# A change to a kernel

A Trainium2 kernel in raw Bass. Each change is traced through the code before it is run; then its result is given, and at the end why.

## The inputs

From the reference program:

~~~python
kernel_name = 'mk_pixart_seq_d4_seqx_r4_d05e4d'
~~~

The reference program's inputs, by name, type and shape:

~~~text
x: float32 [2, 1024, 256]
ctx_1024: float32 [2, 64, 256]
cond_1024: float32 [2, 256]
L0_xcond_Wq: float32 [256, 256]
L0_xcond_bq: float32 [256]
L0_xcond_Wkv: float32 [256, 512]
L0_xcond_bkv: float32 [512]
L0_xcond_Wp: float32 [256, 256]
L0_xcond_bp: float32 [256]
L0_xcond_Wss_q: float32 [256, 512]
L0_xcond_bss_q: float32 [512]
L0_xcond_Wss_kv: float32 [256, 512]
L0_xcond_bss_kv: float32 [512]
L1_xcond_ln_gamma: float32 [256]
L1_xcond_ln_beta: float32 [256]
L1_xcond_Wq: float32 [256, 256]
L1_xcond_Wk: float32 [256, 256]
L1_xcond_Wv: float32 [256, 256]
L1_xcond_router_W: float32 [768, 3]
L1_xcond_router_b: float32 [3]
L1_xcond_e_w1: float32 [3, 768, 512]
L1_xcond_e_b1: float32 [3, 512]
L1_xcond_e_w2: float32 [3, 512, 256]
L1_xcond_e_b2: float32 [3, 256]
L1_xcond_gate_w1: float32 [768, 256]
L1_xcond_gate_b1: float32 [256]
L1_xcond_gate_w2: float32 [256, 256]
L1_xcond_gate_b2: float32 [256]
L1_xcond_out_w: float32 [256, 256]
L1_xcond_out_b: float32 [256]
L2_xcond_W_mod: float32 [256, 1536]
L2_xcond_b_mod: float32 [1536]
L2_xcond_W_qkv: float32 [256, 768]
L2_xcond_b_qkv: float32 [768]
L2_xcond_W_proj: float32 [256, 256]
L2_xcond_b_proj: float32 [256]
L2_xcond_W_qc: float32 [256, 256]
L2_xcond_b_qc: float32 [256]
L2_xcond_W_kvc: float32 [256, 512]
L2_xcond_b_kvc: float32 [512]
L2_xcond_W_cproj: float32 [256, 256]
L2_xcond_b_cproj: float32 [256]
L2_xcond_W_mlp1: float32 [256, 1024]
L2_xcond_b_mlp1: float32 [1024]
L2_xcond_W_mlp2: float32 [1024, 256]
L2_xcond_b_mlp2: float32 [256]
L3_xcond_w_ada: float32 [256, 2304]
L3_xcond_b_ada: float32 [2304]
L3_xcond_w_qkv: float32 [256, 768]
L3_xcond_b_qkv: float32 [768]
L3_xcond_w_so: float32 [256, 256]
L3_xcond_b_so: float32 [256]
L3_xcond_w_q: float32 [256, 256]
L3_xcond_b_q: float32 [256]
L3_xcond_w_kv: float32 [256, 512]
L3_xcond_b_kv: float32 [512]
L3_xcond_w_co: float32 [256, 256]
L3_xcond_b_co: float32 [256]
L3_xcond_w_m1: float32 [256, 2048]
L3_xcond_b_m1: float32 [2048]
L3_xcond_w_m2: float32 [1024, 256]
L3_xcond_b_m2: float32 [256]
~~~

## The kernel

This version passes the check below. Parts that the changes do not touch are left out, as marked.

~~~python
from contextlib import ExitStack
import numpy as np
import concourse.bass as bass
import concourse.mybir as mybir
F32 = mybir.dt.float32
F32R = mybir.dt.float32r
ALU = mybir.AluOpType
ACT = mybir.ActivationFunctionType
X = mybir.AxisListType.X
P = 128
D = 256
KC = D // P
B = 2
L = 1024
T = L // P
NB = 2
TB = T // NB
BLK = TB * P
H = 16
HD = D // H
HC = P // HD
S = 64
SHIFT = 64
E = 3
RH = 512
MC = E * RH // P
HID = 1024
NC_HID = HID // P
TOPK = 16
VS = HD + 1
QK_SCALE = float(HD) ** -0.5
L1_SCALE = float(D) ** -0.5
EPS5, EPS6 = 1e-5, 1e-6
LOWEST = -3.4028234663852886e38
M_SC_Q, M_SH_Q, M_SC_KV, M_SH_KV = 0, 2, 4, 6
M_SH_A, M_SC_A, M_G_A, M_SH_M, M_SC_M, M_G_M = 8, 10, 12, 14, 16, 18
M3_SH_SA, M3_SC_SA, M3_G_SA, M3_SH_CA, M3_SC_CA, M3_G_CA, M3_SH_ML, M3_SC_ML, M3_G_ML = range(20, 38, 2)
N_MOD = 38
M_BG = 38
GATED = (M_G_A, M_G_M, M3_G_SA, M3_G_CA, M3_G_ML)
SCALES = (M_SC_Q, M_SC_KV, M_SC_A, M_SC_M, M3_SC_SA, M3_SC_CA, M3_SC_ML)
M_HB = 48
N_MC = 62
C_BQ0, C_BP0, C_BK0, C_GAMMA, C_BETA, C_GB2, C_OUTB = range(62, 76, 2)
C_BQ2, C_BK2, C_BQC, C_BKC, C_BCP, C_BM1 = 76, 78, 80, 82, 84, 86
C_BQ3, C_BK3, C_BQ3C, C_BK3C, C_BM13 = 94, 96, 98, 100, 102
C_COND, C_B2 = 118, 122
N_COL = 128
N_LN, N_Q, N_RES = 8, 3, 8
N_HT = 2 * N_LN + 2
NP = H // 2
N_RING = 2 + H * T + NP
N_KEY = 4 * T * NP + 2 * NP
KA = 3 * HD + 2
N_SPR = 12 * 16
N_FIRST = N_SPR + 2 * 16
# ... lines 57 to 63 stand in the diff
N_POOL3 = 5
N_DVE3 = NB * NC_HID - N_POOL3
YT_ORDER = {1: 0, 4: 1, 7: 2}
N_ROW = 8
R_G_A, R_G_SA, R_G_CA, R_BP0, R_B_A, R_BCP, R_B_SA, R_B_CA = range(N_ROW)
def turns_before(m):
    return sum(2 * T * p + T * half + 9 < m for p in range(NP) for half in range(2))
TAIL = UNITS - LEAD
TAIL_KEY = 2 * TAIL + turns_before(UNITS)
def key_entries(p, half):
    return 2 * max(0, 2 * T * p + T * half + 10 - LEAD) + 2 * p + half + 1
def key_bank(n):
    k = n - TAIL_KEY
    spare = [4 + (TAIL_KEY + i + 2) % 3 for i in range(3)] + [1, 3]
    return 4 + (n + 2) % 3 if k < 0 else spare[k % 5]
def bursts_of(n):
    u = n % (2 * T)
    if n < 4 or u == 4:
        return ()
    return {5: (n - 5,), 6: (n - 5,), 7: (n - 5, n - 4)}.get(u, (n - 4,))
def bursts_at_end(n):
    first = (NP - 1) * T
    return {2 * first + 2: (first - 1,), 2 * first + 4: (), 2 * first + 6: (first, first + 1)}.get(n, (n // 2 - 2,))
def build(nc, out, g):
    es = ExitStack()
    with es:
        base = (nc.sbuf_base + 63) // 64 * 64
        top = [base]
        def at(name, shape, dt, offset):
            return nc.alloc_sbuf_tensor_at(name, shape, dt, offset=offset)
        def keep(name, shape, dt=F32):
            size = int(np.prod(shape[1:])) * 4
            o = top[0]
            top[0] = o + (size + 31) // 32 * 32
            return at(name, shape, dt, o)
        def region(size):
            o = top[0]
# ... lines 101 to 140 left out
        mxT = keep("mxT", [2 * T, 2, P], F32R)
        filler = keep("filler", [P, BLK], F32R)
        row_of = keep("row_of", [P, B * N_ROW], F32R)
        row_hl = keep("row_hl", [P, D], F32R)
# ... lines 145 to 147 left out
        RA = region(40 * 1024 + 64)
# ... lines 149 to 221 left out
        qx = at("qx", [P, 4, L], F32R, RA)
# ... lines 223 to 247 left out
        ps = es.enter_context(nc.psum_tensor("ps", [P, 8, 512], F32))
# ... lines 249 to 271 left out
        ot_turned, passed = sem("ot_turned"), sem("passed")
        fill_ld, spread_ld, mrow_ld = sem("fill_ld"), [sem(f"spread_ld{i}") for i in range(3)], [sem("mrow_ld0"), sem("mrow_ld1")]
# ... lines 274 to 280 left out
        v_done, v_ready, v2_clear = sem("v_done"), sem("v_ready"), sem("v2_clear")
        ring_ready, ring_read, hi_ready, lo_ready, full_done, full_ready = (sem(n) for n in (
            "ring_ready", "ring_read", "hi_ready", "lo_ready", "full_done", "full_ready"))
        st_ready, st_read, pv2_done, acc_read, mt_ready = (sem(n) for n in (
            "st_ready", "st_read", "pv2_done", "acc_read", "mt_ready"))
# ... lines 286 to 289 left out
        gates_spread, gates_ready, gates_in = sem("gates_spread"), sem("gates_ready"), sem("gates_in")
# ... lines 291 to 316 left out
        def load_constants(eng):
            for tile, name in ((parity, "c_parity"), (head_mask, "c_head_mask"), (ones_ctx, "c_ones_ctx")):
                eng.dma_start(tile[:, :], g[name]).then_inc(consts_ld, 16)
            for i, name in enumerate(("L0_xcond_bkv", "L2_xcond_b_kvc", "L3_xcond_b_kv")):
                eng.dma_start(s_vb[:, i, :], g[name][D:2 * D].unsqueeze(0).broadcast_to([P, D])).then_inc(consts_ld, 16)
            for tile, name, a, z in ((vb2, "L2_xcond_b_qkv", 2 * D, 3 * D), (vb3, "L3_xcond_b_qkv", 2 * D, 3 * D),
                                     (rb, "L1_xcond_router_b", 0, E)):
                eng.dma_start(tile[:, :], g[name][a:z].unsqueeze(0).broadcast_to([P, z - a])).then_inc(consts_ld, 16)
# ... lines 325 to 331 left out
        def _(sp):
# ... lines 333 to 336 left out
                xb, o = g["x"][b, :, :], TB * ((2 * b + k) % 3)
                if k == 0:
                    sp.dma_start(x[:, o:o + TB, :], xb[SHIFT:SHIFT + BLK, :].rearrange("(t p) d -> p t d", p=P)).then_inc(x_ld[b][0], 16)
                else:
                    sp.dma_start(x[:, o:o + TB - 1, :], xb[SHIFT + BLK:L - SHIFT, :].rearrange("(t p) d -> p t d", p=P)).then_inc(x_ld[b][1], 16)
                    sp.dma_start(x[0:SHIFT, o + TB - 1, :], xb[L - SHIFT:L, :]).then_inc(x_ld[b][1], 16)
                    sp.dma_start(x[SHIFT:P, o + TB - 1, :], xb[0:SHIFT, :]).then_inc(x_ld[b][1], 16)
            load_x(0, 0)
            load_x(0, 1)
            for e in range(E):
                sp.dma_start(s_an[:, e, :, :], rows(g["L1_xcond_e_w1"][e, 2 * D:3 * D, :])).then_inc(s_an_ld, 16)
            sp.dma_start(s_gan[:, :, :], rows(g["L1_xcond_gate_w1"][2 * D:3 * D, :])).then_inc(s_an_ld, 16)
            sp.dma_start(s_ran[:, :, :], rows(g["L1_xcond_router_W"][2 * D:3 * D, :])).then_inc(s_an_ld, 16)
            for e in range(E):
                sp.dma_start(s_ev[:, e, :, :], rows(g["L1_xcond_e_w1"][e, D:2 * D, :])).then_inc(s_ev_ld, 16)
            sp.dma_start(s_gev[:, :, :], rows(g["L1_xcond_gate_w1"][D:2 * D, :])).then_inc(s_ev_ld, 16)
            sp.dma_start(s_rev[:, :, :], rows(g["L1_xcond_router_W"][D:2 * D, :])).then_inc(s_ev_ld, 16)
            def load_ra():
                for tile, name in ((wq0, "L0_xcond_Wq"), (wp0, "L0_xcond_Wp")):
                    sp.dma_start(tile[:, :, :], rows(g[name])).then_inc(wq_ld, 16)
                for tile, name in ((wg2, "L1_xcond_gate_w2"), (wout, "L1_xcond_out_w")):
                    sp.dma_start(tile[:, :, :], rows(g[name])).then_inc(ra_ld, 16)
                sp.dma_start(wqk2[:, :, :], rows(g["L2_xcond_W_qkv"][:, 0:2 * D])).then_inc(ra_ld, 16)
                sp.dma_start(wv2[:, :, :], rows(g["L2_xcond_W_qkv"][:, 2 * D:3 * D])).then_inc(ra_ld, 16)
                for e in range(E):
                    sp.dma_start(w1[:, e, :, :], rows(g["L1_xcond_e_w1"][e, 0:D, :])).then_inc(ra_ld, 16)
                sp.dma_start(wg1[:, :, :], rows(g["L1_xcond_gate_w1"][0:D, :])).then_inc(ra_ld, 16)
                sp.dma_start(w2[:, :, :], g["L1_xcond_e_w2"].rearrange("e (k p) n -> p (e k) n", p=P)).then_inc(ra_ld, 16)
            load_ra()
            load_x(1, 0)
            sp.wait_ge(set_act, 7)
            sp.dma_start(vw2[S:2 * S, 0, :], vw2[0:S, 0, :]).then_inc(ev_doubled, 16)
            sp.dma_start(vw2[0:S, 1, :], vw2[S:2 * S, 1, :]).then_inc(ev_doubled, 16)
            for b in range(B):
                sp.wait_ge(w2_done, b * 2 * MC + 2 * MC)
                sp.wait_ge(re_done, b * 2 * E + 2 * E)
                for tile, name in ((wproj, "L2_xcond_W_proj"), (wqc, "L2_xcond_W_qc"), (wcp, "L2_xcond_W_cproj"),
# ... lines 374 to 379 stand in the diff
                sp.dma_start(w3b[:, :, :], rows(g["L3_xcond_w_m2"])).then_inc(rc2_ld, 16)
                if b + 1 < B:
                    sp.wait_ge(w32_done, b * NB * NC_HID + NC_HID)
                    load_ra()
                ob, o0, o1 = out[b, :, :], TB * (2 * b % 3), TB * ((2 * b + 1) % 3)
                sp.wait_ge(x_final, b * NB + 1)
                sp.dma_start(ob[SHIFT:SHIFT + BLK, :].rearrange("(t p) d -> p t d", p=P), x[:, o0:o0 + TB, :]).then_inc(out_stored[0], 16)
                if b + 1 < B:
                    sp.wait_ge(out_stored[0], b * 16 + 16)
                    load_x(b + 1, 1)
                sp.wait_ge(x_final, b * NB + 2)
                sp.dma_start(ob[SHIFT + BLK:L - SHIFT, :].rearrange("(t p) d -> p t d", p=P), x[:, o1:o1 + TB - 1, :]).then_inc(out_stored[1], 16)
                sp.dma_start(ob[L - SHIFT:L, :], x[0:SHIFT, o1 + TB - 1, :]).then_inc(out_stored[1], 16)
                sp.dma_start(ob[0:SHIFT, :], x[SHIFT:P, o1 + TB - 1, :]).then_inc(out_stored[1], 16)
            sp.wait_ge(out_stored[0], B * 16)
            sp.wait_ge(out_stored[1], B * 48)
        @block.tensor
        def _(pe):
            def linear(bank, w, m, src, each=None):
                for c in range(KC):
                    if each is not None:
                        pe.wait_ge(each[0], each[1] + c + 1)
                    ins = pe.matmul(ps[:, bank, :], w[:, c, m * P:(m + 1) * P], src[:, c, :],
                                    start=c == 0, stop=c == KC - 1)
                return ins
            pe.wait_ge(ident_ld, 16)
            pe.wait_ge(set_dve, 1)
            for v in range(3):
                for c in range(KC):
                    ins = pe.transpose(ps[:, 1 + v, c * P:(c + 1) * P], s_xh[:, v, c * P:(c + 1) * P], ident[:, :])
            ins.then_inc(set_pe, 1)
            pe.wait_ge(s_q_ld, 16)
            for i in range(KC):
                for j in range(KC):
                    ins = pe.transpose(ps[:, 6, (j * KC + i) * P:(j * KC + i + 1) * P], s_q1[:, i, j * P:(j + 1) * P], ident[:, :])
            ins.then_inc(set_pe, 1)
            pe.wait_ge(rows_ld[0], 12 * 16)
# ... lines 417 to 506 left out
            for b in range(B):
# ... lines 508 to 533 left out
                def projection(row, k, w, src, bank, sources):
                    column = row_of[:, N_ROW * b + row:N_ROW * b + row + 1].broadcast_to([P, P])
                    for j in range(TB // 2):
                        if j == 0 and sources[0] is not None:
                            pe.wait_ge(*sources[0])
                        pe.matmul(ps[:, bank + j, :], column, row_hl[:, :].unsqueeze(1).broadcast_to([P, 2, D]), start=True, stop=False)
# ... lines 540 to 661 left out
                def turn_evidence(k):
                    pe.wait_ge(p1_ready, b * NB + k + 1)
                    pe.sem_inc(passed, 1)
# ... lines 665 to 684 left out
                def turn_logits(k):
# ... lines 686 to 688 left out
                    pe.sem_inc(passed, 1)
# ... lines 690 to 810 left out
                pe.wait_ge(v_ready, b * 3 + 1)
                linear(2, wqk2, KC, hT[:, 0]).then_inc(full_done, 1)
                def full_step(j, cols=slice(0, BLK)):
                    qk, k, c = j // 2 % 2, j // 4, j % 2
                    ins = pe.matmul(ps[:, (7, 6, 7, 6)[j // 2], cols], wqk2[:, c, (qk * KC + 1) * P:(qk * KC + 2) * P], hT[:, k, c, cols],
                                    start=c == 0 and cols.start == 0, stop=c == KC - 1 and cols.stop == BLK)
                    if c == KC - 1 and cols.stop == BLK:
                        ins.then_inc(full_done, 1)
                full_step(0)
                full_step(1)
                ln(2, 1)
                full_step(2)
# ... lines 823 to 830 left out
                def take_key():
                    n = keys[0]
                    keys[0] += 1
                    if n < TAIL_KEY + 3:
                        if n >= 3:
                            pe.wait_ge(st_read, b * N_KEY + n - 2)
                    elif n < TAIL_KEY + 5:
                        pe.wait_ge(ring_read, b * N_RING + uses[0])
                    else:
                        pe.wait_ge(st_read, b * N_KEY + n - 4)
                    return key_bank(n)
                def query_scores(p, u):
                    bank = take()
                    if p == 0:
                        for e in range(2):
                            r, t, half = slice(64 * e, 64 * e + 3 * HD), u // T * TB + u % TB, u % T // TB
                            ins = pe.matmul(ps[:, bank + e, :], qx[r, 0, t * P:(t + 1) * P], kx[r, 0, half * 512:(half + 1) * 512],
                                            start=True, stop=True)
                    else:
                        e, t = 1 - u % 2, u // 2
                        r = slice(64 * e, 64 * e + 3 * HD)
                        for half in range(2):
                            ins = pe.matmul(ps[:, bank + half, :], qx[r, p % 4, t * P:(t + 1) * P], kx[r, p % 4, half * 512:(half + 1) * 512],
                                            start=True, stop=True)
                    ins.then_inc(ring_ready, 1)
                def turn_maxima(p, half):
                    bank = take_key()
                    pe.wait_ge(mt_ready, b * 2 * NP + 2 * p + half + 1)
                    pe.transpose(ps[0:2 * T, bank, 0:P], mhl[:, p % 2, half, :, :, :].rearrange("p e i t -> p (e i t)").bitcast(F32), ident[:, :]).then_inc(st_ready, 1)
                def key_scores(p, u, i):
                    half, e, kc = u // T, u % 2, 2 * (u % T // 2) + i
# ... lines 862 to 864 left out
                    pe.matmul(ps[:, bank, :], kx[r, p % 4, kc * P:(kc + 1) * P], qx[r, p % 4, half * 512:(half + 1) * 512],
                              start=True, stop=True).then_inc(st_ready, 1)
                def weigh_values(w, i):
                    p, half, kc = w // T, w % T // TB, 2 * (w % TB) + i
                    pe.wait_ge(st_read, b * N_KEY + entry_of[2 * w + 1])
                    if w == 2 and i == 0:
                        pe.wait_ge(v_ready, b * 3 + 3)
                    if kc == 0 and half == 0 and p >= 1:
                        pe.wait_ge(acc_read, b * NP + p)
                    for e in range(2):
                        weights = pt[:, (2 * w + e) % 8, i * BLK:(i + 1) * BLK].rearrange("p (j a c) -> p j a c", a=2, c=P)
                        for part in range(2):
                            o = 32 * (2 * e + part)
                            ins = pe.matmul(ps[o:o + 32, 7, half * 2 * P:(half + 1) * 2 * P], v2[:, kc, VS * (2 * p + e):VS * (2 * p + e) + 32],
                                            weights[:, :, part, :], start=kc == 0 and half == 0, stop=kc == T - 1 and half == 1)
                    if i == 1:
                        ins.then_inc(pv2_done, 1)
                def finish(p):
                    bank = take()
                    pe.wait_ge(acc_read, b * NP + p + 1)
                    for j in range(TB):
                        ins = pe.transpose(ps[:, bank, j * P:(j + 1) * P], accS[:, p % 2, j * P:(j + 1) * P], ident[:, :])
                    ins.then_inc(ring_ready, 1)
                linear(take() + 1, wqk2, KC, hT[:, 1], (hT_ready, b * 2 * N_HT + 10)).then_inc(ring_ready, 1)
                linear(take() + 1, wqk2, 0, hT[:, 1]).then_inc(ring_ready, 1)
                full_step(3)
                values(1, (0,))
                pe.wait_ge(v2_clear, b + 1)
                first = N_SPR // 2
                loads = {1: 3 * b * N_SPR + N_SPR, 2: 2 * b * N_SPR + N_SPR, 3: b * (first + 2 * N_SPR) + first + N_SPR, 4: 3 * b * N_SPR + 2 * N_SPR,
                         5: 2 * b * N_SPR + 2 * N_SPR, 6: b * (first + 2 * N_SPR) + first + 2 * N_SPR, 7: 3 * b * N_SPR + 3 * N_SPR}
                for n in range(-LEAD, TAIL):
                    (p, u), m = divmod(n, 2 * T), n + LEAD
                    q, at_m = divmod(m, 2 * T)
                    if n >= 0:
                        if n == 0:
                            pe.wait_ge(gates_ready, b + 1)
                        elif n == 1:
                            pe.wait_ge(full_ready, b * 4 + 4)
                        elif n == 6 * T:
                            pe.wait_ge(fill_ld, b * N_FILL + N_FILL)
                        if u % T == 0:
                            pe.wait_ge(mrow_ld[u // T], (b * NP + p + 1) * N_MROW)
                        key_scores(p, u, 0)
                    if m == 0:
                        pe.wait_ge(first_ld, b * N_FIRST + N_FIRST)
                    elif m == TB:
                        pe.wait_ge(fill_ld, b * N_FILL + N_SPR // 2)
                    elif m == T:
                        pe.wait_ge(spread_ld[0], b * (first + 2 * N_SPR) + first)
                    elif m == 9:
                        pe.wait_ge(full_ready, b * 4 + 2)
                        turn_maxima(0, 0)
                    elif at_m == 0:
                        pe.wait_ge(spread_ld[q % 3], loads[q])
                    query_scores(q, at_m)
                    left, right = slice(0, 2 * P), slice(2 * P, BLK)
                    if m < 6:
# ... lines 923 to 953 stand in the diff
                    if at_m == 9 and 1 <= q < NP:
                        turn_maxima(q, 0)
                    elif at_m == 1 and 1 <= q <= NP:
                        turn_maxima(q - 1, 1)
                    if u == 13 and p >= 1:
                        finish(p - 1)
                for n in range(TAIL, UNITS, 2):
                    p, u = divmod(n, 2 * T)
                    if u % T == 0:
                        pe.wait_ge(mrow_ld[u // T], (b * NP + p + 1) * N_MROW)
                    for i in range(2):
                        for j in range(2):
                            key_scores(p, u + j, i)
                    for w in bursts_at_end(n):
                        for i in range(2):
                            weigh_values(w, i)
                    if n == TAIL:
                        turn_maxima(NP - 1, 1)
                    if u == 12:
                        finish(p - 1)
                for w in (UNITS // 2 - 2, UNITS // 2 - 1):
                    for i in range(2):
                        weigh_values(w, i)
                finish(NP - 1)
                assert uses == [N_RING] and keys == [N_KEY]
                for k in range(NB):
                    pe.wait_ge(ring_read, b * N_RING + N_RING)
                    for c in range(KC):
                        for t in range(TB):
                            ins = pe.transpose(ps[:, 4 * k + c, t * P:(t + 1) * P], xhat[:, TB * k + t, c * P:(c + 1) * P], ident[:, :])
                        ins.then_inc(ot_turned, 1)
                pe.wait_ge(rc1_ld, b * 9 * 16 + 9 * 16)
                pe.wait_ge(gates_in, b * 3 + 3)
                h0 = b * 2 * N_HT + 12
                projection(R_B_A, 0, wproj, hT, 2, (None, (hT_ready, h0 + 1), (hT_ready, h0 + 2)))
                projection(R_B_A, 1, wproj, hT, 6, (None, (hT_ready, h0 + 3), (hT_ready, h0 + 4)))
                context_attention(1, 3, 8, wqc, 3, wcp)
# ... lines 991 to 1065 left out
                def window_scores(u):
# ... lines 1067 to 1074 left out
                    for odd in range(2):
# ... lines 1076 to 1078 left out
                        for r in range(4):
                            rows = slice(32 * r, 32 * r + 32)
                            ins = pe.matmul(ps[:, 4 + r, odd * P:(odd + 1) * P], minus_max[rows, c, odd * S:odd * S + 1].broadcast_to([32, P]), maxW[rows, k, o:o + P], start=False, stop=True)
# ... lines 1082 to 1152 left out
                def top_turn(t):
# ... lines 1154 to 1156 left out
                    for half in range(2):
                        if half and t:
                            pe.wait_ge(to_ready, t0 + t)
                        for j in range(4):
                            ins = pe.transpose(ps[:, 2 + half, j * P:(j + 1) * P], prob3[:, (t + 2) % 3, (4 * half + j) * P:(4 * half + j + 1) * P], ident[:, :])
# ... lines 1162 to 1289 left out
        def _(act):
# ... lines 1291 to 1311 left out
            for bb in range(B):
                for c in range(KC):
                    col = C_COND + bb * KC + c
                    ins = act.activation(s_crep[:, c, bb, :], colT[:, col:col + 1].broadcast_to([P, P]), ACT.Copy)
# ... lines 1316 to 1334 left out
            for b in range(B):
# ... lines 1336 to 1441 left out
                def high_part(qk, k, bank):
                    col = (C_BQ2, C_BK2)[qk]
                    affine(dense[2 * qk][:, k * BLK:(k + 1) * BLK], ps[:, bank, :], 1.0, colT[:, col:col + 1]).then_inc(hi_ready, 1)
                for qk in range(2):
                    act.wait_ge(full_done, b * 6 + qk + 1)
                    high_part(qk, 0, 2 * qk)
                ln(2, 1, (mod, M_SC_A, M_SH_A))
                def next_key():
                    n = keys[0]
                    keys[0] += 1
                    act.wait_ge(st_ready, b * N_KEY + n + 1)
                    return key_bank(n)
                def maximum_rows(half):
                    act.activation(mxT[:, half, :], ps[0:2 * T, next_key(), 0:P], ACT.Copy).then_inc(st_read, 1)
                def probabilities(n, i):
                    bank = next_key()
                    if n % 2 == 0 and i == 0 and n >= 8:
                        act.wait_ge(pv2_done, b * T * NP + n // 2 - 3)
                    act.activation(pt[:, n % 8, i * 512:(i + 1) * 512], ps[:, bank, :], ACT.Exp, scale=QK_SCALE).then_inc(st_read, 1)
                def outputs(p):
                    act.wait_ge(pv2_done, b * T * NP + T * p + T)
                    if p >= 2:
                        act.wait_ge(ring_ready, u0 + turned[p - 2])
                    act.activation(accS[:, p % 2, :], ps[:, 7, :], ACT.Copy).then_inc(acc_read, 1)
                def full_part(qk, k, bank):
                    col = (C_BQ2, C_BK2)[qk] + 1
                    affine(full[qk][:, k, :], ps[:, bank, :], 1.0, colT[:, col:col + 1]).then_inc(full_ready, 1)
                act.wait_ge(ring_ready, u0 + 1)
                high_part(1, 1, 1)
                act.wait_ge(ring_ready, u0 + 2)
                high_part(0, 1, 3)
                act.wait_ge(full_done, b * 6 + 4)
                full_part(0, 0, 7)
                full_part(1, 0, 6)
                act.wait_ge(v_done, b * NB + NB)
                act.wait_ge(v2_clear, b + 1)
                for j in range(2):
# ... lines 1479 to 1488 stand in the diff
                scored = 2
                for n in range(-LEAD, UNITS):
                    (p, u), m = divmod(n, 2 * T), n + LEAD
                    q, at_m = divmod(m, 2 * T)
                    if m < UNITS:
                        scored += 1
                    if 0 <= n < TAIL:
                        probabilities(n, 0)
                        probabilities(n, 1)
                    elif n >= TAIL and n % 2:
                        for i in range(2):
                            for unit in (n - 1, n):
                                probabilities(unit, i)
                    if at_m == 9 and 1 <= q < NP:
                        maximum_rows(0)
                    elif at_m == 1 and 1 <= q <= NP:
                        maximum_rows(1)
                    if u == 3 and p >= 1:
                        outputs(p - 1)
                    if u == 13 and p >= 1:
                        scored += 1
                        turned[p - 1] = scored
                outputs(NP - 1)
                for k in range(NB):
                    for c in range(KC):
                        act.wait_ge(ot_turned, b * NB * KC + k * KC + c + 1)
                        act.activation(hT[:, k, c, :], ps[:, 4 * k + c, :], ACT.Copy).then_inc(hT_ready, 1)
                context_attention(1, 3, None, C_BQC, 4, (mod, M_SC_M, M_SH_M))
                n0 = b * NB * NC_HID
                def mlp_out(done, k, scale, bias):
                    act.wait_ge(done, n0 + k * NC_HID + NC_HID)
                    residual(k, 4 + 2 * k, scale, bias)
                for n in range(NB * NC_HID):
                    act.wait_ge(h2_done, n0 + n + 1)
                    if n >= 4:
                        act.wait_ge(w22_done, n0 + n - 3)
                    m = n % NC_HID
# ... lines 1526 to 1576 left out
                def turned(t):
                    for half in range(2):
                        act.wait_ge(tp_turned, 2 * t0 + 2 * t + half + 1)
                        if t >= 2:
                            act.wait_ge(tpv_done, t0 + t - 1)
                        act.activation(probT[:, t % 2, 4 * half:4 * half + 4, :], ps[:, 2 + half, :].rearrange("p (j q) -> p j q", q=P), ACT.Copy).then_inc(tpT_ready, 1)
# ... lines 1583 to 1665 left out
        def _(dve):
# ... lines 1667 to 1681 left out
            dve.memset(row_hl[64:, :].bitcast(F32), 0.0)
# ... lines 1683 to 1714 left out
            dve.tensor_copy(filler[:, :].rearrange("p (a q) -> p a q", q=P), ident[:, :].unsqueeze(1).broadcast_to([P, TB, P]))
            dve.tensor_tensor(row_of[:, :], ident[:, 0:B * N_ROW], ident[:, 32:32 + B * N_ROW], ALU.add).then_inc(set_dve, 1)
# ... lines 1717 to 1732 left out
            def pair_keys(b, i):
                for c in range(KC):
                    ins = dve.tensor_tensor(kpair[:, c, :, :], kT2[:, i, c, b, :].unsqueeze(1).broadcast_to([P, 2, S]),
                                            parity[:, :].unsqueeze(2).broadcast_to([P, 2, S]), ALU.mult)
                ins.then_inc(kpair_ready, 1)
            def plus_biases(first, bank, lot, lots, chunks):
                n = lots * chunks
                rows = ps[:, bank, :].rearrange("p (q i s) -> p s i q", q=4, i=4)
                return dve.tensor_tensor(mod2[:, :, first:first + n].rearrange("p b (i q) -> p b i q", q=chunks),
                                         rows[:, 0:B, lot:lot + lots, 0:chunks],
                                         colT[:, first:first + n].rearrange("p (i q) -> p i q", q=chunks).unsqueeze(1).broadcast_to([P, B, lots, chunks]), ALU.add)
# ... lines 1744 to 1758 left out
            for i, m in enumerate(GATED):
                o = M_BG + KC * i
                ins = dve.tensor_tensor(mod2[:, :, o:o + KC], mod2[:, :, m:m + KC],
                                        colT[:, o:o + KC].unsqueeze(1).broadcast_to([P, B, KC]), ALU.mult)
            link(ins)
            for dup in range(2):
                to = s_cols[:, :, 32 * dup:32 * dup + B * N_ROW].rearrange("p c (b j) -> p b j c", j=N_ROW)
                dve.tensor_copy(to[:, :, R_G_A, :], mod2[:, :, M_G_A:M_G_A + KC])
                dve.tensor_copy(to[:, :, R_G_SA, :], mod2[:, :, M3_G_SA:M3_G_SA + KC])
                dve.tensor_copy(to[:, :, R_G_CA, :], mod2[:, :, M3_G_CA:M3_G_CA + KC])
                dve.tensor_copy(to[:, :, R_BP0, :], colT[:, C_BP0:C_BP0 + KC].unsqueeze(1).broadcast_to([P, B, KC]))
                dve.tensor_copy(to[:, :, R_BCP, :], colT[:, C_BCP:C_BCP + KC].unsqueeze(1).broadcast_to([P, B, KC]))
# ... lines 1771 to 1794 left out
            link(dve.tensor_copy(row_hl[0:64, :], ps[0:64, 0, 0:D]))
            dve.tensor_tensor(row_hl[32:64, :], ps[32:64, 0, 0:D], row_hl[32:64, :].bitcast(F32), ALU.subtract).then_inc(set_dve, 1)
            dve.wait_ge(set_dve, 14)
            normalise(0, 0, 1)
            for b in range(B):
# ... lines 1800 to 1815 left out
                def build_keys(i):
                    for c in range(KC):
                        dve.tensor_tensor(kblk[:, c, :, :], kT[:, i, c, :].unsqueeze(1).broadcast_to([P, HC, S]),
                                                head_mask[:, :].unsqueeze(2).broadcast_to([P, HC, S]), ALU.mult)
                    dve.tensor_copy(vx[:, :, 0:2 * HD], v_ctx[:, i, :, :])
                    dve.tensor_copy(vx[:, :, 2 * HD:], ones_ctx[:, :].unsqueeze(1).broadcast_to([P, HC, 64 - 2 * HD])).then_inc(kblk_ready, 1)
                def outputs(t, bank, u0, done, turned, ready):
# ... lines 1823 to 1828 left out
                    dve.tensor_tensor(o_tok[:, t % 2, :].rearrange("p (j a d) -> p j a d", j=HC, a=2), o[:, :, 0:2 * HD].rearrange("p j (a d) -> p j a d", a=2),
                                      r.unsqueeze(3).broadcast_to([P, HC, 2, HD]), ALU.mult).then_inc(ready, 1)
# ... lines 1831 to 1855 left out
                def evidence_centre(k):
# ... lines 1857 to 1859 left out
                    dve.tensor_tensor(p1[:, k, :, 0, :], sc, r1m[:, k, :].unsqueeze(2).broadcast_to([P, TB, S]), ALU.subtract).then_inc(p1_sub, 1)
                def evidence_divide(k):
# ... lines 1862 to 1864 left out
                    for copy in (1, 0):
                        ins = dve.tensor_tensor(p1[:, k, :, copy, :], p1[:, k, :, 0, :], r1m[:, k, :].unsqueeze(2).broadcast_to([P, TB, S]), ALU.mult)
# ... lines 1867 to 1875 left out
                def logits_centre(k):
                    dve.wait_ge(lg_done, b * NB + k + 1)
                    link(dve.tensor_tensor(lg[:, :, 0:E], ps[:, 2 + 3 * k, 0:TB * E].rearrange("p (t e) -> p t e", e=E),
                                           rc[:, :].unsqueeze(1).broadcast_to([P, TB, E]), ALU.add))
                    link(dve.tensor_tensor(lg[:, :, 0:E], lg[:, :, 0:E], evidence(k)[:, :, S:], ALU.add))
                    link(dve.tensor_reduce(rm[:, k, :], lg[:, :, 0:E], X, ALU.max))
                    dve.tensor_tensor(lg[:, :, 0:E], lg[:, :, 0:E], rm[:, k, :].unsqueeze(2).broadcast_to([P, TB, E]), ALU.subtract).then_inc(lg_sub, 1)
                def logits_divide(k):
# ... lines 1884 to 1886 left out
                    for o in (32, 0):
                        ins = dve.tensor_tensor(lg[:, :, o:o + E], lg[:, :, 0:E], rm[:, k, :].unsqueeze(2).broadcast_to([P, TB, E]), ALU.mult)
# ... lines 1889 to 1928 left out
                def add_v2(k):
                    dve.wait_ge(v_done, b * NB + k + 1)
                    for j in range(2):
                        t = TB * k + 2 * j
                        ins = dve.tensor_tensor(v2[:, t:t + 2, 0:H * VS].rearrange("p t (h d) -> p t h d", d=VS)[:, :, :, 0:HD], ps[:, 2 + 2 * k + j, :].rearrange("p (t h d) -> p t h d", t=2, d=HD),
                                                vb2[:, :].rearrange("p (h d) -> p h d", d=HD).unsqueeze(1).broadcast_to([P, 2, H, HD]), ALU.add)
                    ins.then_inc(v_ready, 1)
# ... lines 1936 to 2002 left out
                def maxima(p, half):
                    dve.wait_ge(ring_read, u0 + uses[0])
                    top = mm[:, p % 2, :, half * TB:(half + 1) * TB]
                    if p == 0:
                        link(dve.tensor_tensor(top, mmq[:, 0, :, :], mmq[:, 1, :, :], ALU.max))
                    link(dve.tensor_copy(mhl[:, p % 2, half, :, 0, :], top))
                    dve.tensor_tensor(mhl[:, p % 2, half, :, 1, :], top, mhl[:, p % 2, half, :, 0, :].bitcast(F32), ALU.subtract).then_inc(mt_ready, 1)
                def finish(p):
                    acc = place()[:, 0, :].rearrange("p (j e h c) -> p j e h c", j=TB, e=2, h=2)
                    link(dve.reciprocal(fr[:, p % 2, :, :].rearrange("p j (e h) -> p j e h", h=2), acc[:, :, :, :, HD]))
                    for half in range(2):
                        ins = dve.tensor_tensor(xhat[:, half::2, 2 * HD * p:2 * HD * (p + 1)].rearrange("p t (e d) -> p t e d", d=HD),
                                                acc[:, :, :, half, 0:HD],
                                                fr[:, p % 2, :, :].rearrange("p j (e h) -> p j e h", h=2)[:, :, :, half].unsqueeze(3).broadcast_to([P, TB, 2, HD]), ALU.mult)
# ... lines 2017 to 2022 left out
                for n in range(-LEAD, UNITS):
                    (p, u), m = divmod(n, 2 * T), n + LEAD
# ... lines 2025 to 2031 left out
                finish(NP - 1)
# ... lines 2033 to 2061 left out
                def add_v3(k):
                    dve.wait_ge(v3_done, b * NB + k + 1)
                    for j in range(2):
                        t = TB * k + 2 * j
                        for odd in range(2):
                            o = HD * odd
                            ins = dve.tensor_tensor(
                                v3[:, t:t + 2, :, :].rearrange("p t (j o) d -> p t j o d", o=2)[:, :, :, odd, o:o + HD],
                                ps[:, 6 - 2 * k + j, :].rearrange("p (t j d) -> p t j d", t=2, d=2 * HD)[:, :, :, o:o + HD],
                                vb3[:, :].rearrange("p (j d) -> p j d", d=2 * HD)[:, :, o:o + HD].unsqueeze(1).broadcast_to([P, 2, H // 2, HD]), ALU.add)
# ... lines 2072 to 2108 left out
                def best(t):
                    dve.wait_ge(ts_read, t0 + t + 1)
                    dve.sem_inc(passed, 1)
# ... lines 2112 to 2114 left out
                def mark(t):
# ... lines 2116 to 2119 left out
                    dve.sem_inc(passed, 1)
# ... lines 2121 to 2203 left out
        def _(pool):
# ... lines 2205 to 2213 left out
            for b in range(B):
                def ln(i, blocks=range(NB)):
                    for k in blocks:
                        pool.wait_ge(ve_ready, b * 2 * N_LN + 2 * i + k + 1)
                        pool.tensor_tensor(rstd[:, k, :], ve[:, k, :], minus_half[:, :], ALU.pow).then_inc(rstd_ready, 1)
                ln(0)
                pool.wait_ge(xhat_ready, b * 2 * N_LN * TB + 2 * TB)
                if b == 0:
                    pool.wait_ge(ev_doubled, 32)
                else:
                    pool.wait_ge(w32_done, b * NB * NC_HID)
                pool.tensor_copy(vw[:, :], vw2[:, b, :]).then_inc(vw_hi, 1)
                pool.wait_ge(vw_hi, b + 1)
                pool.tensor_tensor(vw[S:2 * S, :], vw2[S:2 * S, b, :], vw[S:2 * S, :].bitcast(F32), ALU.subtract).then_inc(vw_ready, 1)
                pool.wait_ge(vw_ready, b + 1)
                pool.wait_ge(ra_ld, b * N_RA + N_RA)
                pool.sem_inc(passed, 1)
                for i, (parts, w, dims) in enumerate(((w1p, w1, "p e c n -> p (e c n)"), (w2p, w2, "p m n -> p (m n)"))):
                    hi, lo, whole = (t[(slice(None),) * len(t.shape)].rearrange(dims) for t in (parts[0], parts[1], w))
                    pool.tensor_copy(hi, whole).then_inc(weight_hi, 1)
                    pool.wait_ge(weight_hi, b * 7 + i + 1)
                    pool.tensor_tensor(lo, whole, hi.bitcast(F32), ALU.subtract).then_inc(e_split, 1)
                ln(1)
                ln(2, (0,))
                def part(qk, part, p, cols, done):
                    wide = (qx, kx)[qk]
                    for e in range(2):
                        r = 32 * (p % 4) + HD * e
                        for i in range(3):
                            if ((0, 1, 0), (0, 0, 1))[qk][i] == part:
                                pool.dma_start(wide[64 * e + HD * i:64 * e + HD * (i + 1), p % 4, cols], dense[2 * qk + part][r:r + HD, cols]).then_inc(done, 16)
                def spread(p, qks=range(2)):
                    if p == NP // 2:
                        pool.wait_ge(lo_ready, b * 4 + 4)
                    if p >= 4:
                        pool.wait_ge(st_ready, b * N_KEY + 4 * T * (p - 3) + turns_before(2 * T * (p - 3) + LEAD - 1))
                        pool.sem_inc(passed, 1)
# ... lines 2251 to 2262 stand in the diff
                pool.sem_inc(passed, 1)
                for e in range(2):
                    pool.dma_start(kx[64 * e + 3 * HD:64 * e + KA, 0:3, :], g["c_fill"][:, 0:3, :]).then_inc(first_ld, 16)
                pool.wait_ge(hi_ready, b * 6 + 1)
                part(0, 0, 0, low, first_ld)
                ln(2, (1,))
                pool.wait_ge(hi_ready, b * 6 + 2)
                part(1, 0, 0, low, first_ld)
                pool.wait_ge(y_turned, b * 4 * N_RES + 8)
                pool.sem_inc(passed, 1)
                pool.memset(v2[:, :, H * VS:], 0.0)
                pool.memset(v2[:, :, 0:H * VS].rearrange("p t (h d) -> p t h d", d=VS)[:, :, :, HD:VS], 1.0).then_inc(v2_clear, 1)
                pool.wait_ge(lo_ready, b * 4 + 1)
                part(0, 1, 0, low, first_ld)
                pool.wait_ge(lo_ready, b * 4 + 2)
                part(1, 1, 0, low, first_ld)
                pool.wait_ge(hi_ready, b * 6 + 3)
                part(1, 0, 0, high, fill_ld)
                pool.wait_ge(ring_read, b * N_RING + 1)
                part(1, 1, 0, high, fill_ld)
                pool.wait_ge(hi_ready, b * 6 + 4)
                part(0, 0, 0, high, spread_ld[0])
                pool.wait_ge(ring_read, b * N_RING + 2)
                part(0, 1, 0, high, spread_ld[0])
                spread(1)
                pool.wait_ge(v_done, b * NB + NB)
                pool.wait_ge(fill_ld, b * N_FILL + N_SPR // 2)
                pool.sem_inc(passed, 1)
# ... lines 2291 to 2297 stand in the diff
                        v_in = v2[:, TB:T, 0:H * VS].rearrange("p t (h d) -> p t h d", d=VS)[:, :, :, 0:HD]
                        pool.tensor_tensor(v_in, v_in, vb2[:, :].rearrange("p (h d) -> p h d", d=HD).unsqueeze(1).broadcast_to([P, TB, H, HD]), ALU.add).then_inc(v_ready, 1)
                    elif p == 1:
                        pool.wait_ge(full_ready, b * 4 + 4)
                        pool.wait_ge(first_ld, b * N_FIRST + N_FIRST)
                        pool.wait_ge(fill_ld, b * N_FILL + N_FILL)
                        pool.wait_ge(spread_ld[0], b * (N_SPR // 2 + 2 * N_SPR) + N_SPR // 2 + N_SPR)
                        pool.wait_ge(spread_ld[1], 3 * b * N_SPR + N_SPR)
                        pool.wait_ge(spread_ld[2], 2 * b * N_SPR + N_SPR)
                        pool.sem_inc(passed, 1)
                        for qk in range(2):
                            pool.tensor_copy(dense[2 * qk][:, :].rearrange("p (k q) -> p k q", k=NB), full[qk]).then_inc(hi_ready, 1)
                            pool.wait_ge(hi_ready, b * 6 + 4 + qk + 1)
# ... lines 2311 to 2317 stand in the diff
                        spread(4)
                    elif p + 3 < NP:
                        spread(p + 3, (1,))
                    if p in (1, 2, 3):
                        if p == 1:
                            pool.wait_ge(gates_ready, b + 1)
                            pool.wait_ge(rc1_ld, b * 9 * 16 + 9 * 16)
                            pool.sem_inc(passed, 1)
                        w = (wproj, wso, wco)[p - 1]
                        pool.tensor_tensor(w[:, :, :], w[:, :, :], gates[:, p - 1, :].unsqueeze(1).broadcast_to([P, KC, D]), ALU.mult).then_inc(gates_in, 1)
                ln(3)
                pool.wait_ge(pv2_done, b * T * NP + T * NP)
                pool.wait_ge(xhat_ready, b * 2 * N_LN * TB + 8 * TB)
                pool.wait_ge(rc1_ld, b * 9 * 16 + 9 * 16)
                pool.sem_inc(passed, 1)
                for i, (parts, w) in enumerate(((w1s, wm1), (w2s, wm2))):
                    pool.tensor_copy(parts[:, 0, :, :], w[:, :, :]).then_inc(weight_hi, 1)
                    pool.wait_ge(weight_hi, b * 7 + 2 + i + 1)
                    pool.tensor_tensor(parts[:, 1, :, :], w[:, :, :], parts[:, 0, :, :].bitcast(F32), ALU.subtract).then_inc(w_split, 1)
                def split3(i, hi, lo, whole):
                    pool.tensor_copy(hi, whole).then_inc(weight_hi, 1)
                    pool.wait_ge(weight_hi, b * 7 + 4 + i + 1)
                    pool.tensor_tensor(lo, whole, hi.bitcast(F32), ALU.subtract).then_inc(w3_split, 1)
                pool.wait_ge(rc2_ld, b * 32 + 32)
                pool.wait_ge(w_split, b * 2 + 2)
                pool.sem_inc(passed, 1)
                split3(0, w3ap[0][:, :, :], w3ap[1][:, :, :], w3a[:, :, :])
                pool.wait_ge(q_done, b * 4 * N_Q + 8)
                pool.sem_inc(passed, 1)
                split3(1, w3b_hi[0][:, :, :], w3b_lo[:, 0:NC_HID // 2, :], w3b[:, 0:NC_HID // 2, :])
                ln(4)
                ln(5, (0,))
                pool.wait_ge(h2_done, b * NB * NC_HID + NB * NC_HID)
                pool.sem_inc(passed, 1)
                pairs = v3[:, :, :, :].rearrange("p t (j o) d -> p (t j) o d", o=2)
                pool.memset(pairs[:, :, 0, HD:2 * HD], 0.0)
                pool.memset(pairs[:, :, 1, 0:HD], 0.0).then_inc(v3_clear, 1)
                ln(5, (1,))
                pool.wait_ge(v3_ready, b * NB + NB)
                pool.sem_inc(passed, 1)
# ... lines 2358 to 2360 left out
                def centre(t):
                    pool.wait_ge(top_marked, t0 + t + 1)
                    sc = prob3[:, (t + 2) % 3, :].rearrange("p (h s) -> p h s", s=S)
                    pool.tensor_tensor(sc, sc, m8[:, t % 2, :, 0].unsqueeze(2).broadcast_to([P, H, S]), ALU.subtract).then_inc(top_sub, 1)
# ... lines 2365 to 2428 left out
~~~

## The check

Each version is built for the chip and then run in the instruction-level simulator with its race detector on. The run must end, and the outputs must be finite and agree with the reference within bounds. A version can fail by a data race, a semaphore race, a deadlock, NaN or inf, wrong values, a read of memory that it has not written, or a refusal by the build. The simulator fills memory that was never written with NaN and refuses most reads of bytes that still belong to an earlier tile. The race detector takes semaphore waits and drains, with what follows from them, as order. Queue order serves between TensorE's matmuls and transposes, except in the row-tile case below; on another engine it does not order a compute instruction's write after an earlier compute instruction's read, whatever the distance. It also counts as data races, when nothing orders them, two engines on one PSUM bank and 32-partition quadrant, reads included; two matmuls from different row tiles of one tiling mode into one bank and quadrant; and two Pool instructions in which different Q7 cores both read or both write the same 16 partitions, the cores being counted from each operand's start partition. A wait on an engine's compute instruction covers its earlier compute instructions. Most reads of SBUF or PSUM bytes last written under another tensor's name are refused, padding included.

## Change 1, to the kernel above

~~~diff
--- before.py
+++ after.py
@@ -57,7 +57,7 @@
 N_FILL = N_SPR // 2 + 2 * 16
 N_MROW = 2 * 16
 UNITS = H * T
-LEAD = 14
+LEAD = 12
 N_RA = 9 * 16
 N_UNIT = T * KC
 N_CU = NB * KC
@@ -374,6 +374,12 @@
                                    (wm1, "L2_xcond_W_mlp1"), (wm2, "L2_xcond_W_mlp2"), (wqkv3, "L3_xcond_w_qkv"),
                                    (wso, "L3_xcond_w_so"), (wq3, "L3_xcond_w_q"), (wco, "L3_xcond_w_co")):
                     sp.dma_start(tile[:, :, :], rows(g[name])).then_inc(rc1_ld, 16)
+                for p in range(NP):
+                    for half in range(2):
+                        sp.wait_ge(st_read, b * N_KEY + key_entries(p, half))
+                        for e in range(2):
+                            r = 64 * e + 3 * HD
+                            sp.dma_start(qx[r:r + 2, p % 4, half * BLK:(half + 1) * BLK].rearrange("r (t c) -> r t c", c=P).bitcast(F32), mxT[T * e:T * (e + 1), half, :].bitcast(F32)).then_inc(mrow_ld[half], 16)
                 sp.wait_ge(ring_read, b * N_RING + N_RING)
                 sp.wait_ge(pv2_done, b * T * NP + T * NP)
                 sp.dma_start(w3a[:, :, :], rows(g["L3_xcond_w_m1"])).then_inc(rc2_ld, 16)
@@ -923,31 +929,28 @@
                         values(1, (1 + m // 2,), (m % 2,))
                     elif m == 6:
                         pe.wait_ge(full_ready, b * 4 + 1)
-                        full_step(4, left)
+                        full_step(4)
                     elif m == 7:
-                        full_step(4, right)
-                        full_step(5, left)
+                        full_step(5)
                     elif m == 8:
-                        full_step(5, right)
+                        pe.wait_ge(v_ready, b * 3 + 2)
+                        for j in range(3):
+                            o = N_ROW * b + R_G_A + j
+                            ins = pe.matmul(ps[:, 4 + j // 2, j % 2 * D:(j % 2 + 1) * D], row_of[:, o:o + 1].broadcast_to([P, P]), row_hl[:, :], start=True, stop=True)
+                        ins.then_inc(gates_spread, 1)
                     elif m == 9:
                         pe.wait_ge(st_read, b * N_KEY + 1)
                         full_step(6, left)
                     elif m == 10:
                         full_step(6, right)
+                        full_step(7, left)
                     elif m == 11:
-                        full_step(7, left)
-                        pe.wait_ge(v_ready, b * 3 + 2)
-                        for j in range(3):
-                            o = N_ROW * b + R_G_A + j
-                            ins = pe.matmul(ps[:, 4 + j // 2, j % 2 * D:(j % 2 + 1) * D], row_of[:, o:o + 1].broadcast_to([P, P]), row_hl[:, :], start=True, stop=True)
-                        ins.then_inc(gates_spread, 1)
-                    elif m == 12:
                         full_step(7, right)
-                    elif m == 13:
-                        pe.wait_ge(full_ready, b * 4 + 3)
                     if n >= 0:
                         key_scores(p, u, 1)
-                    if 13 <= m and n < 4:
+                    if n == 0:
+                        pe.wait_ge(full_ready, b * 4 + 3)
+                    if 0 <= n < 4:
                         keep_busy(7, 2)
                     for i in bursts_of(n):
                         weigh_values(i // 2, i % 2)
@@ -1479,10 +1482,10 @@
                     ins = act.activation(v2[:, TB + 2 * j:TB + 2 * j + 2, 0:H * VS].rearrange("p t (h d) -> p t h d", d=VS)[:, :, :, 0:HD],
                                          ps[:, 4 + j, :].rearrange("p (t h d) -> p t h d", t=2, d=HD), ACT.Copy)
                 ins.then_inc(v_ready, 1)
-                maximum_rows(0)
                 act.wait_ge(gates_spread, b + 1)
                 act.activation(gates[:, 0:2, :], ps[:, 4, :].rearrange("p (j n) -> p j n", j=2), ACT.Copy)
                 act.activation(gates[:, 2, :], ps[:, 5, 0:D], ACT.Copy).then_inc(gates_ready, 1)
+                maximum_rows(0)
                 act.wait_ge(full_done, b * 6 + 6)
                 full_part(0, 1, 7)
                 full_part(1, 1, 6)
@@ -2251,12 +2254,9 @@
                     for qk in qks:
                         for i in range(2):
                             part(qk, i, p, slice(0, L), spread_ld[p % 3])
-                def maximum_rows(p, half):
+                def follow_maxima(p, half):
                     pool.wait_ge(st_read, b * N_KEY + key_entries(p, half))
                     pool.sem_inc(passed, 1)
-                    for e in range(2):
-                        r = 64 * e + 3 * HD
-                        pool.dma_start(qx[r:r + 2, p % 4, half * BLK:(half + 1) * BLK].rearrange("r (t c) -> r t c", c=P), mxT[T * e:T * (e + 1), half, :]).then_inc(mrow_ld[half], 16)
                 low, high = slice(0, BLK), slice(BLK, L)
                 pool.wait_ge(h1_done, b * NB * MC + NB * MC)
                 pool.wait_ge(w2_done, b * NB * MC + NB * MC)
@@ -2291,7 +2291,7 @@
                 for e in range(2):
                     pool.dma_start(kx[64 * e + 3 * HD:64 * e + KA, 3, :], g["c_fill"][:, 3, :]).then_inc(fill_ld, 16)
                 for p in range(NP):
-                    maximum_rows(p, 0)
+                    follow_maxima(p, 0)
                     if p == 0:
                         spread(2)
                         pool.wait_ge(v_ready, b * 3 + 2)
@@ -2311,7 +2311,7 @@
                             pool.tensor_tensor(dense[2 * qk + 1][:, :].rearrange("p (k q) -> p k q", k=NB), full[qk], dense[2 * qk][:, :].rearrange("p (k q) -> p k q", k=NB).bitcast(F32), ALU.subtract).then_inc(lo_ready, 1)
                     elif p + 3 < NP:
                         spread(p + 3, (0,))
-                    maximum_rows(p, 1)
+                    follow_maxima(p, 1)
                     if p == 0:
                         spread(3)
                     elif p == 1:
~~~

### Trace

1. The hunks in order:
   - LEAD goes 14 to 12, so UNITS=128 gives TAIL=116 and TAIL_KEY moves.
   - SP gains 16 pairs of mxT to qx DMAs per batch, on mrow_ld, behind st_read.
   - PE: full_step 4 and 5 become whole-width. The gate matmuls (banks 4, 5) move from m=11 to m=8. full_step(7, left) moves to m=10 and (7, right) to m=11. The full_ready+3 wait and keep_busy(7,2) move to n=0.
   - ACT: gates are copied before maximum_rows(0).
   - Pool: maximum_rows becomes follow_maxima, which keeps its wait and `passed` but issues no DMA; there are two call sites.

2. Key entries. Turns sit at m=9+8k. turns_before(128) gives k=0..14, which is 15, so TAIL_KEY=232+15=247.
   - key_entries(0,0)=2*max(0,-2)+1=1. The turn at m=9 (n=-3) is entry 0, and its read makes st_read 1.
   - (0,1): the turn is at m=17, n=5, after 12 score entries and one turn, so the count is 14. The formula gives 2*6+2=14.
   - (7,1): in the tail loop it follows four score entries, so 247+4+1=252. The formula gives 2*118+16=252.
   - All three agree.

3. Does the tail keep one order on PE and ACT? PE at n=116 writes (116,0), (117,0), (116,1), (117,1), then turn_maxima(7,1). ACT at n=117 runs `for i ... for unit in (n - 1, n)`. Then m=129 gives q=8 and at_m=1, so maximum_rows(1) follows. The orders match.
   - Entries 247..249 wait for n-2 reads. Entries 250 and 251 take banks 1 and 3 and wait ring_read for all uses. All 128 queries were issued by n=115. Later entries wait n-4, the fifth entry back. finish(6) takes a ring bank while the spares are banks 1 and 3.

4. Bursts at the join. bursts_of(113..115) gives 109, 110 and 111, so w=55 is complete. bursts_at_end(116) is (), 118 gives 56 and 57, then 58 to 61, then 62 and 63. The entry for 114 is simply unused. w=56 waits acc_read 7, from ACT's outputs(6) at n=115, which waits pv2_done for 56 bursts, all issued. Unit 120 on ACT waits 57 bursts, and w=56 is issued at PE n=118. No cycle.

5. The mrow deadline. PE waits `mrow_ld[u // T]` at n=16p+8half, and the turn is at n=16p+8half-3. For (0,0) that is -3 before 0, and for (7,1) it is the loop at 116 before 120. Each turn precedes the wait it feeds.

6. The SP DMAs. Is the operand legal? Both sides are `.bitcast(F32)`, 2x4x128 elements against 8x128. The Trainium skill (DMA: Bandwidth & Descriptors) says a cast needs the GpSimd path and that a float32r source is read as float32. Here the dtypes are equal, so there is no cast. Reading such bytes as F32R on PE also occurs for row_hl, which is cleared through a F32 view. SBUF to SBUF on SP also occurs for vw2.

7. Are the source and destination ordered? The SP wait is exactly the count that includes the ACT write of mxT.
   - qx rows 48..49 of slot p%4 were last read by key_scores of p-4, before the turn on PE, hence before ACT's read and st_read.
   - Query scores read rows 0..47 and spreads write rows 0..47.
   - Old RA bytes: Pool's waits precede its first_ld DMAs. PE waits first_ld at m=0, then turns, ACT reads and SP follows, so the chain carries over.
   - mxT is rewritten for p+1 after PE passed its mrow_ld wait for p at n=16p+8half; the turn for p+1 is at n=16p+8half+13. The same chain separates the mrow_ld increments of p and p+1.

8. Can SP block? The loop sits after the rc1_ld loads and before waits for N_RING and all pv2_done, which come later anyway. Nothing needed inside the attention is queued behind it, since spreads and fills are on Pool. Closed.

9. Gates at m=8. Banks 4 and 5 were last read by ACT's copies of values, covered by `v_ready, b * 3 + 2`. ACT waits gates_spread after that increment and then reads them. Entries 1 and 2 use banks 4 and 5 at n=0, after gates_ready. PE needs no maximum_rows before m=8, and ACT's maximum_rows(0) gets st_ready at m=9, so the swapped order matches PE. The placement of `gates` is left out.

10. Banks 6 and 7.
   - full_step(4) waits full_ready 1 and starts the whole bank. Step 5 stops it and increments full_done to 5.
   - Turn (0,0) in bank 6 waits full_ready 2. full_step(6, left) waits st_read 1 and its start clears the bank's bits, so 6-right overwrites and 7-left and 7-right add. The Trainium skill on PSUM states that rule.
   - full_done reaches 6 at m=11. keep_busy in bank 7 waits full_ready 3 at n=0. Entry 3 in bank 6 belongs to n=1, which waits full_ready 4. ACT reaches those after maximum_rows(0). Closed.

11. A coincidence: finish(p-1) at u=13 now has m=16(p+1)+9, the same trip as turn_maxima(q,0); with 14 it was two trips later. PE turns first and then finishes. If DVE ran finish before maxima(q,0) there, PE would wait mt_ready while DVE waited for the finish transpose. The calls in the DVE loop are left out. maxima only needs query units up to at_m=7 and the printed code shows no later requirement, so no failure is shown. ACT's `turned` count matches PE: the query is counted first, then the finish.

12. Pool spread(p) for p>=4 waits 32(p-3)+turns with m<16(p-3)+11. That includes the turn at 16(p-3)+9, which is n=16(p-3)-3. The count reaches the last key_scores of p-4. spread(p) reuses spread_ld[p%3] after PE's wait at m=16(p-3). follow_maxima keeps Pool's order.

13. Weighing: the riskiest new access is SP's write of qx rows 48..49, closed by `sp.wait_ge(st_read, b * N_KEY + key_entries(p, half))`. What stays open is the unseen DVE order of step 11 and the placement of gates. The forecast is a pass.

Verdict before the run: it passes the check (chance of passing: 77 in 100).

### Result

The version passed the check. It also gave the right result on a Trainium2 chip.

## Why change 1 passed

A near version failed with a semaphore race:

~~~text
SemaphoreRace: Pool (I-16061) increments semaphore 197:spread_ld0 from 96 to 112 and is not ordered after PE (I-1436)'s wait for it >= 96, which can be met by Pool (I-16023) (incremented it to 16), Pool (I-16024) (incremented it to 32), Pool (I-16025) (incremented it to 48), Pool (I-16026) (incremented it to 64), Pool (I-16028) (incremented it to 80), Pool (I-16029) (incremented it to 96) and also by Pool (I-16024) (incremented it to 32), Pool (I-16025) (incremented it to 48), Pool (I-16026) (incremented it to 64), Pool (I-16028) (incremented it to 80), Pool (I-16029) (incremented it to 96) and this update: on hardware the wait may pass after either.
~~~

From that version to this one:

~~~diff
--- before.py
+++ after.py
@@ -2255,4 +2255,7 @@
                         for i in range(2):
                             part(qk, i, p, slice(0, L), spread_ld[p % 3])
+                def follow_maxima(p, half):
+                    pool.wait_ge(st_read, b * N_KEY + key_entries(p, half))
+                    pool.sem_inc(passed, 1)
                 low, high = slice(0, BLK), slice(BLK, L)
                 pool.wait_ge(h1_done, b * NB * MC + NB * MC)
@@ -2289,4 +2292,5 @@
                     pool.dma_start(kx[64 * e + 3 * HD:64 * e + KA, 3, :], g["c_fill"][:, 3, :]).then_inc(fill_ld, 16)
                 for p in range(NP):
+                    follow_maxima(p, 0)
                     if p == 0:
                         spread(2)
@@ -2308,4 +2312,5 @@
                     elif p + 3 < NP:
                         spread(p + 3, (0,))
+                    follow_maxima(p, 1)
                     if p == 0:
                         spread(3)
~~~

The place most easily broken is a wait count on `spread_ld[0]`. Batch 0 brings it to 96 with `part(0, 0, 0, high, spread_ld[0])` (4 DMAs) and `part(0, 1, 0, high, spread_ld[0])` (2 DMAs). PE waits for that 96 at `elif m == T:`, m=8. The next increment is `spread(3)`, and `spread` waits on `st_ready` only `if p >= 4`.

Moving the mxT DMAs to SP could have removed Pool's waits with them. The change keeps them: `follow_maxima(0, 0)` waits `st_read` 1. That read follows PE's `turn_maxima(0, 0)` at m=9, after the m=8 wait. `follow_maxima(0, 1)` waits for 14, later still. Either call orders `spread(3)` after PE's wait.

The near version lacks exactly these waits, and its message shows Pool raising `spread_ld0` "from 96 to 112", not ordered after PE's wait for 96. That increment is `spread(3)`'s first. Its `v_ready` wait does not help, since ACT makes that increment without needing PE's m=8. The deciding rule comes from the message: an increment that could also meet a wait which did not count it must be ordered after that wait or after the increments that the wait counted.

The trace in hindsight. The forecast was right, but the deciding risk was only half closed. Step 12 tested `spread_ld` reuse for "p>=4", where `spread` has its own wait. `spread(3)`, which has none, was left to "follow_maxima keeps Pool's order", without the counts 96 and 112 or PE's wait at m=8. Recounted, TAIL_KEY 247, entries 1, 14 and 252, the bursts and the spread waits all hold. Step 11 rested on left-out DVE calls and step 9 on the unseen placement of `gates`; step 3's ring banks also lie in left-out lines. The pass settles these doubts for the simulator, and the chip run gave the right result too.

To carry over. When DMAs move from one queue to another, check whether the waits that preceded them also ordered the old queue's later semaphore increments after another engine's waits, especially the first reuse of a rotating semaphore.
